# A change to a kernel

A Trainium2 kernel in raw Bass. Each change is traced through the code before it is run; then its result is given, and at the end why.

## The inputs

The reference program's inputs, by name, type and shape:

~~~text
r_item_his: int32 [512, 256]
r_seq_lens: int32 [512]
L0_rec_embedding: float32 [125000, 64]
L0_rec_gate_kernel: float32 [192, 256]
L0_rec_gate_bias: float32 [256]
L0_rec_cand_kernel: float32 [192, 128]
L0_rec_cand_bias: float32 [128]
~~~

## The kernel

This version passes the check below.

~~~python
import concourse.bass as bass
from concourse import mybir
from contextlib import ExitStack
F32 = mybir.dt.float32
F32R = mybir.dt.float32r
BF16 = mybir.dt.bfloat16
I32 = mybir.dt.int32
ALU = mybir.AluOpType
ACT = mybir.ActivationFunctionType
AX = mybir.AxisListType
P = 128
LANES = 2
HALF_STEPS = 2
QUAD_STEPS = 2 * HALF_STEPS
COLS = HALF_STEPS * LANES * P
HOLD = 2.0 ** 100
def gru_kernel(nc, item_his, seq_lens, embedding, gate_kernel, gate_bias, cand_kernel, cand_bias, out):
    B, T = item_his.shape
    N_ITEMS, D = embedding.shape
    H = cand_bias.shape[0]
    GROUPS = B // P
    assert GROUPS == 4 and H == P and 2 * D == P
    STEPS = 2 * T + 4 * QUAD_STEPS
    MASK_BLOCKS = -(-STEPS // P)
    REC = T + 2
    MAX_TURN = T // QUAD_STEPS + 1
    MAX_QUADS = MAX_TURN + T // QUAD_STEPS
    TURN_BITS = MAX_TURN.bit_length()
    QUAD_SHIFT = QUAD_STEPS.bit_length() - 1
    COPY_BITS = 4
    EARLY = 4 * HALF_STEPS
    assert EARLY <= 2 * QUAD_STEPS
    TURN_BLOCKS = -(-(MAX_QUADS + 2) // P)
    sorted_dram = nc.dram_tensor("sorted_dram", [B, REC], I32, kind="Internal").ap()
    ended_dram = nc.dram_tensor("ended_dram", [MASK_BLOCKS * P, LANES * P], BF16, kind="Internal").ap()
    turn_dram = nc.dram_tensor("turn_dram", [TURN_BLOCKS * P, LANES * P], I32, kind="Internal").ap()
    ctx = ExitStack()
    with ctx:
        def sb(name, shape, dt):
            return ctx.enter_context(nc.sbuf_tensor(name, shape, dt))
        def pb(name):
            return ctx.enter_context(nc.psum_tensor(name, [P, COLS], F32))
        def sem(name):
            return ctx.enter_context(nc.semaphore(name))
        len_row_i = sb("len_row_i", [P, B], I32)
        key_row = sb("key_row", [P, B], F32)
        number_row = sb("number_row", [P, B], F32)
        records = sb("records", [P, GROUPS, REC], I32)
        wrap = sb("wrap", [P, GROUPS, T], F32)
        number_col = sb("number_col", [P, GROUPS], F32)
        key_col = sb("key_col", [P, GROUPS], F32)
        above = sb("above", [P, GROUPS, B], F32)
        rank_f = sb("rank_f", [P, GROUPS], F32)
        ranked = sb("ranked", [P, GROUPS, REC], I32)
        items = sb("items", [P, LANES, STEPS], I32)
        shifted = sb("shifted", [P, LANES, STEPS], I32)
        early_items = sb("early_items", [P, LANES, EARLY], I32)
        turns_first = sb("turns_first", [P, LANES], I32)
        turn_col = sb("turn_col", [P, LANES], I32)
        turn_col_1 = sb("turn_col_1", [P, LANES], I32)
        turn_col_f = sb("turn_col_f", [P, LANES], F32)
        turn_bits = sb("turn_bits", [P, TURN_BITS, LANES], I32)
        before_turn = sb("before_turn", [P, LANES, T], I32)
        upper = sb("upper", [P, GROUPS], F32)
        place_f = sb("place_f", [P, GROUPS], F32)
        place_i = sb("place_i", [P, GROUPS], I32)
        to_place = sb("to_place", [P, GROUPS, B], BF16)
        len_wide = sb("len_wide", [P, GROUPS, P], BF16)
        early_f = sb("early_f", [P, GROUPS, EARLY + 1], F32)
        early_rest = sb("early_rest", [P, GROUPS, EARLY + 1], F32)
        early_part = sb("early_part", [P, GROUPS, 3, EARLY + 1], BF16)
        early_sum = sb("early_sum", [P, GROUPS, 3, EARLY + 1], F32)
        early = sb("early", [P, GROUPS, EARLY + 1], I32)
        mirror = sb("mirror", [P, GROUPS], F32)
        len_f = sb("len_f", [P, GROUPS], F32)
        ones = sb("ones", [P, P], F32)
        zeros = sb("zeros", [P, P], F32)
        ident = sb("ident", [P, P], F32)
        len_row = sb("len_row", [P, GROUPS, P], F32)
        len_up = sb("len_up", [P, GROUPS, P], I32)
        quad_row = sb("quad_row", [P, GROUPS, P], I32)
        turn_step = sb("turn_step", [P, LANES, P], F32)
        column_quads = sb("column_quads", [P, LANES, P], F32)
        most = sb("most", [P, 1], F32)
        counts = sb("counts", [P, 1 + LANES], I32)
        least = sb("least", [P, LANES], F32)
        second_end = sb("second_end", [P, LANES, P], F32)
        step_col = sb("step_col", [P, MASK_BLOCKS], F32)
        first_over = sb("first_over", [P, MASK_BLOCKS, LANES * P], F32)
        second_on = sb("second_on", [P, MASK_BLOCKS, LANES * P], F32)
        ended = sb("ended", [P, MASK_BLOCKS, LANES * P], BF16)
        turns = sb("turns", [P, TURN_BLOCKS, LANES * P], I32)
        w_x = sb("w_x", [P, 3 * H], F32)
        w_x_hi = sb("w_x_hi", [P, 3 * H], F32R)
        w_x_lo = sb("w_x_lo", [P, 3 * H], F32R)
        w_h = sb("w_h", [P, 3 * H], F32)
        bias_row = sb("bias_row", [1, 3 * H], F32)
        bias_rest = sb("bias_rest", [1, 2, 3 * H], F32)
        bias_part = sb("bias_part", [1, 4, 3 * H], BF16)
        bias_w = sb("bias_w", [4, 3 * H], BF16)
        turn_now = sb("turn_now", [P, LANES, P], I32)
        item_now = [sb(f"item_now{j}", [P, 4], I32) for j in range(2)]
        x_raw = [sb(f"x_raw{j}", [P, 4, D], F32) for j in range(2)]
        x_split = [sb(f"x_split{j}", [P, 4, 2, D], F32) for j in range(2)]
        x_parts = [sb(f"x_parts{j}", [P, COLS], F32R) for j in range(2)]
        aux = [sb(f"aux{j}", [4, COLS], BF16) for j in range(2)]
        h = [sb(f"h{l}", [P, P], F32) for l in range(LANES)]
        r_gate = [sb(f"r_gate{l}", [P, P], F32) for l in range(LANES)]
        u_gate = [sb(f"u_gate{l}", [P, P], F32) for l in range(LANES)]
        rh = [sb(f"rh{l}", [P, P], F32) for l in range(LANES)]
        fresh = [sb(f"fresh{l}", [P, P], F32) for l in range(LANES)]
        kept = [sb(f"kept{l}", [P, P], F32) for l in range(LANES)]
        cand = [sb(f"cand{l}", [P, P], F32) for l in range(LANES)]
        first_final = [sb(f"first_final{l}", [P, P], F32) for l in range(LANES)]
        final_rows = sb("final_rows", [P, GROUPS, H], F32)
        RC = [[pb(f"RC{l}{j}") for j in range(2)] for l in range(LANES)]
        U = [pb(f"U{l}") for l in range(LANES)]
        xT = [pb(f"xT{j}") for j in range(2)]
        s_in_len = sem("in_len")
        s_in_his = sem("in_his")
        s_in_w = sem("in_w")
        s_in_bias = sem("in_bias")
        s_bias_rows = sem("bias_rows")
        s_const = sem("const")
        s_pool = sem("pool_chain")
        s_dve = sem("dve_chain")
        s_w_hi = sem("w_x_hi_ready")
        s_w_lo = sem("w_x_lo_ready")
        s_ends = sem("ends_ready")
        s_cleared = sem("first_final_cleared")
        s_wrapped = sem("wrapped")
        s_bias_part = sem("bias_part_ready")
        s_bias_rest = sem("bias_rest_ready")
        s_scattered = sem("scattered")
        s_ranked = sem("ranked_landed")
        s_to_place = sem("to_place_ready")
        s_lens = sem("lens_spread")
        s_counts = sem("counts_ready")
        s_early_parts = sem("early_parts_ready")
        s_early = sem("early_items_ready")
        s_items = sem("items_ready")
        s_ended = sem("ended_ready")
        s_ended_out = sem("ended_stored")
        s_aux = sem("aux_ready")
        s_item_now = sem("item_now_ready")
        s_item_seen = sem("item_now_seen")
        s_x = [sem(f"x_landed{j}") for j in range(2)]
        s_end = [sem(f"ended_landed{j}") for j in range(2)]
        s_xT = sem("xT_ready")
        s_hi = sem("hi_ready")
        s_lo = sem("lo_ready")
        s_parts = sem("x_parts_ready")
        s_xu = sem("x_update_done")
        s_h = [sem(f"h_ready{l}") for l in range(LANES)]
        s_rpre = [sem(f"r_pre{l}") for l in range(LANES)]
        s_upre = [sem(f"u_pre{l}") for l in range(LANES)]
        s_cpre = [sem(f"c_pre{l}") for l in range(LANES)]
        s_r = [sem(f"r_gate{l}") for l in range(LANES)]
        s_u = [sem(f"u_gate{l}") for l in range(LANES)]
        s_c = [sem(f"c_ready{l}") for l in range(LANES)]
        s_rh = [sem(f"rh_ready{l}") for l in range(LANES)]
        s_kept = [sem(f"kept_ready{l}") for l in range(LANES)]
        s_fresh = [sem(f"fresh_ready{l}") for l in range(LANES)]
        s_zeroed = sem("turned_zeroed")
        s_turns = sem("turns_ready")
        s_turns_out = sem("turns_stored")
        s_turn = sem("turn_landed")
        s_turn_seen = sem("turn_seen")
        s_final = sem("final_transposed")
        s_rows = sem("first_rows_ready")
        s_rows_2 = sem("second_rows_ready")
        s_act = sem("act_table")
        s_out = sem("out_stored")
        s_loads_over = sem("loads_over")
        block = ctx.enter_context(nc.Block())
        def pair(lane):
            return slice(lane * HALF_STEPS * P, (lane + 1) * HALF_STEPS * P)
        def r_col(step):
            return slice(step * P, (step + 1) * P)
        def c_col(step):
            return r_col(HALF_STEPS + step)
        def quads(eng):
            eng.wait_ge(s_counts, 1)
            return eng.value_load(counts[0:1, 0:1], min_val=1, max_val=MAX_QUADS)
        def wrap_items(eng, link, g):
            his = records[:, g, 0:T]
            link(eng.tensor_scalar(wrap[:, g, :], his, 0.0, float(N_ITEMS), ALU.is_lt, ALU.mult))
            link(eng.tensor_tensor(wrap[:, g, :], wrap[:, g, :], his, ALU.add))
            return eng.tensor_scalar(his, wrap[:, g, :], 0.0, float(N_ITEMS - 1), ALU.max, ALU.min)
        @block.sync
        def _(sp):
            lens_1 = seq_lens.rearrange("(o b) -> o b", o=1)
            sp.dma_start(len_row_i[:, :], lens_1.to_broadcast([P, B])).then_inc(s_in_len, 16)
            sp.dma_start(records[:, :, T], seq_lens.rearrange("(p g) -> p g", g=GROUPS),
                         allow_slow_non_contiguous=True).then_inc(s_in_len, 16)
            sp.dma_start(records[:, :, 0:T], item_his.rearrange("(p g) t -> p g t", g=GROUPS)).then_inc(s_in_his, 16)
            for half in range(2):
                rows = slice(half * D, half * D + D)
                sp.dma_start(w_x[rows, 0:2 * H], gate_kernel[0:D, :]).then_inc(s_in_w, 16)
                sp.dma_start(w_x[rows, 2 * H:3 * H], cand_kernel[0:D, :]).then_inc(s_in_w, 16)
            sp.dma_start(w_h[:, 0:2 * H], gate_kernel[D:D + H, :]).then_inc(s_in_w, 16)
            sp.dma_start(w_h[:, 2 * H:3 * H], cand_kernel[D:D + H, :]).then_inc(s_in_w, 16)
            sp.dma_start(bias_row[:, 0:2 * H], gate_bias.rearrange("(o b) -> o b", o=1)).then_inc(s_in_bias, 16)
            sp.dma_start(bias_row[:, 2 * H:3 * H], cand_bias.rearrange("(o b) -> o b", o=1)).then_inc(s_in_bias, 16)
            sp.wait_ge(s_scattered, 16 * GROUPS)
            sp.dma_start(ranked[:, :, :], sorted_dram.rearrange("(g p) c -> p g c", p=P)).then_inc(s_ranked, 16)
            sp.wait_ge(s_bias_part, 3)
            sp.wait_ge(s_const, 7)
            for row in range(4):
                sp.dma_start(bias_w[row:row + 1, :], bias_part[0:1, row, :]).then_inc(s_bias_rows, 16)
            def store_ended(blk):
                sp.dma_start(ended_dram[blk * P:(blk + 1) * P, :], ended[:, blk, :]).then_inc(s_ended_out, 16)
            def store_turns(blk):
                sp.wait_ge(s_turns, blk + 1)
                sp.dma_start(turn_dram[blk * P:(blk + 1) * P, :], turns[:, blk, :]).then_inc(s_turns_out, 16)
            def load_turn(quad):
                row = turn_dram[bass.ds(quad, 1), :]
                sp.dma_start(turn_now[:, :, :].rearrange("p l b -> p (l b)"),
                             row.to_broadcast([P, LANES * P])).then_inc(s_turn, 16)
            def load_ended(j, first_step):
                rows = ended_dram[bass.ds(first_step, HALF_STEPS), :].rearrange("s (l b) -> l s b", l=LANES)
                sp.dma_start(aux[j][3:4, :].rearrange("o (l s b) -> o l s b", l=LANES, b=P),
                             rows.unsqueeze(0)).then_inc(s_end[j], 16)
            sp.wait_ge(s_ended, 1)
            store_ended(0)
            store_turns(0)
            sp.wait_ge(s_aux, 1)
            sp.wait_ge(s_ended_out, 16)
            load_ended(0, 0)
            load_ended(1, HALF_STEPS)
            sp.wait_ge(s_turns_out, 16)
            load_turn(1)
            for blk in range(1, TURN_BLOCKS):
                store_turns(blk)
            for blk in range(1, MASK_BLOCKS):
                sp.wait_ge(s_ended, blk + 1)
                store_ended(blk)
            n = quads(sp)
            sp.wait_ge(s_ended_out, 16 * MASK_BLOCKS)
            sp.wait_ge(s_turns_out, 16 * TURN_BLOCKS)
            with sp.Fori(0, n) as q:
                for j in range(2):
                    sp.wait_ge(s_xu, 2 * q + j + 1)
                    load_ended(j, q * QUAD_STEPS + QUAD_STEPS + j * HALF_STEPS)
                sp.wait_ge(s_zeroed, q + 1)
                load_turn(q + 2)
            sp.wait_ge(s_end[0], 16 * n + 16)
            sp.wait_ge(s_end[1], 16 * n + 16)
            sp.wait_ge(s_turn, 16 * n + 16)
            sp.sem_inc(s_loads_over, 1)
        @block.gpsimd
        def _(pool):
            nc.gpsimd.iota(number_row[:, :], pattern=[[1, B]], base=0, channel_multiplier=0,
                           allow_small_or_imprecise_dtypes=True).then_inc(s_const, 1)
            nc.gpsimd.iota(number_col[:, :], pattern=[[1, GROUPS]], base=0, channel_multiplier=GROUPS,
                           allow_small_or_imprecise_dtypes=True).then_inc(s_const, 1)
            nc.gpsimd.iota(records[:, :, T + 1], pattern=[[1, GROUPS]], base=0,
                           channel_multiplier=GROUPS).then_inc(s_const, 1)
            chain = [0]
            def link(ins):
                chain[0] += 1
                ins.then_inc(s_pool, 1)
                pool.wait_ge(s_pool, chain[0])
            link(nc.gpsimd.memset(ident[:, :], 0.0))
            nc.gpsimd.affine_select(out=ident[:, :], in_=ident[:, :], compare_op=ALU.not_equal, fill=1.0,
                                    base=0, pattern=[[-1, P]], channel_multiplier=1).then_inc(s_const, 1)
            nc.gpsimd.memset(zeros[:, :], 0.0)
            nc.gpsimd.memset(ones[:, :], 1.0).then_inc(s_const, 1)
            nc.gpsimd.iota(step_col[:, :], pattern=[[P, MASK_BLOCKS]], base=0, channel_multiplier=1,
                           allow_small_or_imprecise_dtypes=True).then_inc(s_const, 1)
            for j in range(2):
                last = nc.gpsimd.memset(aux[j][:, :], 1.0)
            last.then_inc(s_aux, 1)
            nc.gpsimd.memset(items[:, :, :].rearrange("p l s -> p (l s)"), 0)
            nc.gpsimd.memset(shifted[:, :, :].rearrange("p l s -> p (l s)"), 0).then_inc(s_const, 1)
            link(nc.gpsimd.memset(bias_part[0:1, 3, :], 0.0))
            link(nc.gpsimd.memset(bias_part[0:1, 3, H:2 * H], HOLD))
            for l in range(LANES):
                last = nc.gpsimd.memset(first_final[l][:, :], 0.0)
            last.then_inc(s_cleared, 1)
            nc.gpsimd.memset(h[0][:, :], 0.0).then_inc(s_h[0], 1)
            nc.gpsimd.memset(kept[1][:, :], 0.0)
            nc.gpsimd.memset(u_gate[1][:, :], 1.0)
            nc.gpsimd.memset(cand[1][:, :], 0.0).then_inc(s_c[1], 1)
            for g in range(GROUPS):
                pool.wait_ge(s_wrapped, g + 1)
                pool.indirect_dma_start(sorted_dram[:, :], bass.IndirectOffsetOnAxis(place_i[:, g:g + 1], 0),
                                        records[:, g, :], None).then_inc(s_scattered, 16)
            def gather(j, k, table, first_step):
                now = nc.gpsimd.tensor_copy(item_now[j][:, :].rearrange("p (l s) -> p l s", l=LANES),
                                            table[:, :, bass.ds(first_step, HALF_STEPS)])
                now.then_inc(s_item_now, 1)
                pool.wait_ge(s_item_now, k + 1)
                pool.sem_inc(s_item_seen, 1)
                for c in range(4):
                    pool.indirect_dma_start(x_raw[j][:, c, :], None, embedding[:, :],
                                            bass.IndirectOffsetOnAxis(item_now[j][:, c:c + 1], 0)).then_inc(s_x[j], 16)
            for i, before in enumerate((bias_row[:, :], bias_rest[:, 0, :])):
                pool.wait_ge(s_bias_part, i + 1)
                link(nc.gpsimd.tensor_tensor(bias_rest[:, i, :], before, bias_part[0:1, i, :], ALU.subtract))
                pool.sem_inc(s_bias_rest, 1)
            pool.wait_ge(s_early, 1)
            gather(0, 0, early_items, 0)
            gather(1, 1, early_items, HALF_STEPS)
            pool.wait_ge(s_lo, 1)
            gather(0, 2, early_items, 2 * HALF_STEPS)
            pool.wait_ge(s_lo, 2)
            gather(1, 3, early_items, 3 * HALF_STEPS)
            n = quads(pool)
            pool.wait_ge(s_items, 1)
            with pool.Fori(0, n) as q:
                for j in range(2):
                    pool.wait_ge(s_lo, 2 * q + j + 3)
                    gather(j, 2 * q + j + 4, items, q * QUAD_STEPS + (j + 4) * HALF_STEPS)
            pool.wait_ge(s_x[1], 64 * n + 128)
            pool.sem_inc(s_loads_over, 1)
            for g in range(GROUPS):
                if g < LANES:
                    pool.wait_ge(s_rows, g + 1)
                else:
                    pool.wait_ge(s_rows_2, g + 1 - LANES)
                pool.indirect_dma_start(out[:, :], bass.IndirectOffsetOnAxis(ranked[:, g, T + 1:T + 2], 0),
                                        final_rows[:, g, :], None).then_inc(s_out, 16)
            pool.wait_ge(s_out, 16 * GROUPS)
        @block.tensor
        def _(pe):
            for g in range(GROUPS):
                pe.wait_ge(s_to_place, g + 1)
                last = nc.tensor.matmul(xT[1][:, :], len_wide[:, g, :], to_place[:, g, :],
                                        start=g == 0, stop=g == GROUPS - 1)
            last.then_inc(s_lens, 1)
            for to in range(GROUPS):
                cols = slice(to * 3 * (EARLY + 1), (to + 1) * 3 * (EARLY + 1))
                if to == 0:
                    pe.wait_ge(s_early_parts, 1)
                for g in range(GROUPS):
                    last = nc.tensor.matmul(xT[0][:, cols], to_place[:, g, to * P:(to + 1) * P], early_part[:, g, :, :].rearrange("p t c -> p (t c)"),
                                            start=to + g == 0, stop=True, skip_group_check=True)
            last.then_inc(s_lens, 1)
            pe.wait_ge(s_bias_rows, 64)
            pe.wait_ge(s_w_lo, 1)
            n = quads(pe)
            def transposes(j, lane):
                for c in range(lane * HALF_STEPS, (lane + 1) * HALF_STEPS):
                    rows = x_split[j][:, c, :, :].rearrange("b t d -> b (t d)")
                    last = nc.tensor.transpose(xT[j][:, c * P:(c + 1) * P], rows, ident[:, :])
                return last
            def x_side(out_cols, gate, lane, j, start):
                w = slice(gate * H, (gate + 1) * H)
                nc.tensor.matmul(out_cols, w_x_hi[:, w], x_parts[j][:, pair(lane)], start=start, stop=False,
                                 skip_group_check=True)
                nc.tensor.matmul(out_cols, w_x_lo[:, w], x_parts[j][:, pair(lane)], start=False, stop=False,
                                 skip_group_check=True)
                return nc.tensor.matmul(out_cols, bias_w[:, w], aux[j][:, pair(lane)], start=False, stop=False,
                                        skip_group_check=True)
            def x_reset(j, lane):
                return x_side(RC[lane][j][:, 0:HALF_STEPS * P], 0, lane, j, True)
            def x_candidate(j, lane):
                return x_side(RC[lane][j][:, HALF_STEPS * P:], 2, lane, j, False)
            def x_update(j, lane):
                return x_side(U[lane][:, 0:HALF_STEPS * P], 1, lane, j, True)
            def x_wait(j, k, ended_landed):
                pe.wait_ge(s_parts, LANES * k + LANES)
                pe.wait_ge(s_end[j], ended_landed)
            def recur(out_cols, gate, operand):
                w = slice(gate * H, (gate + 1) * H)
                return nc.tensor.matmul(out_cols, w_h[:, w], operand, start=False, stop=True, skip_group_check=True)
            def reset(j, step, lane, s):
                pe.wait_ge(s_h[lane], s + 1)
                recur(RC[lane][j][:, r_col(step)], 0, h[lane][:, :]).then_inc(s_rpre[lane], 1)
            def update(step, lane):
                recur(U[lane][:, r_col(step)], 1, h[lane][:, :]).then_inc(s_upre[lane], 1)
            def candidate(j, step, lane, s):
                pe.wait_ge(s_rh[lane], s + 1)
                recur(RC[lane][j][:, c_col(step)], 2, rh[lane][:, :]).then_inc(s_cpre[lane], 1)
            for k in range(2):
                pe.wait_ge(s_lo, k + 1)
                transposes(k, 0)
                transposes(k, 1).then_inc(s_xT, 1)
            x_wait(0, 0, 16)
            for l in range(LANES):
                x_reset(0, l)
                x_candidate(0, l)
            reset(0, 0, 0, 0)
            with pe.Fori(0, n) as q:
                for j in range(2):
                    i = 1 - j
                    k = 2 * q + j
                    s = q * QUAD_STEPS + j * HALF_STEPS
                    x_update(j, 0)
                    update(0, 0)
                    candidate(j, 0, 0, s)
                    x_wait(i, k + 1, (q + j + 1) * 16)
                    x_reset(i, 0)
                    reset(j, 0, 1, s)
                    x_update(j, 1).then_inc(s_xu, 1)
                    update(0, 1)
                    pe.wait_ge(s_lo, k + 3)
                    transposes(j, 0)
                    reset(j, 1, 0, s + 1)
                    candidate(j, 0, 1, s)
                    update(1, 0)
                    transposes(j, 1).then_inc(s_xT, 1)
                    x_reset(i, 1)
                    candidate(j, 1, 0, s + 1)
                    x_candidate(i, 0)
                    reset(j, 1, 1, s + 1)
                    update(1, 1)
                    x_candidate(i, 1)
                    reset(i, 0, 0, s + 2)
                    candidate(j, 1, 1, s + 1)
            pe.wait_ge(s_zeroed, n)
            pe.wait_ge(s_parts, LANES * (2 * n + 2))
            for l in range(LANES):
                nc.tensor.transpose(xT[0][:, l * P:(l + 1) * P], first_final[l][:, :], ident[:, :]).then_inc(s_final, 1)
            for l in range(LANES):
                pe.wait_ge(s_h[l], n * QUAD_STEPS + 1)
                nc.tensor.transpose(xT[1][:, l * P:(l + 1) * P], h[l][:, :], ident[:, :]).then_inc(s_final, 1)
        @block.scalar
        def _(act):
            def high_part(j, k, landed, transposed):
                act.wait_ge(s_x[j], landed)
                act.wait_ge(s_xT, transposed)
                nc.scalar.copy(x_split[j][:, :, 0, :].bitcast(F32R), x_raw[j][:, :, :]).then_inc(s_hi, 1)
            def operand(j, lane, k):
                act.wait_ge(s_xT, k + 1)
                nc.scalar.copy(x_parts[j][:, pair(lane)], xT[j][:, pair(lane)]).then_inc(s_parts, 1)
            def reset(j, step, lane, s):
                act.wait_ge(s_rpre[lane], s + 1)
                nc.scalar.activation(r_gate[lane][:, :], RC[lane][j][:, r_col(step)], ACT.Sigmoid).then_inc(s_r[lane], 1)
            def update(step, lane, s):
                act.wait_ge(s_upre[lane], s + 1)
                nc.scalar.activation(u_gate[lane][:, :], U[lane][:, r_col(step)], ACT.Sigmoid).then_inc(s_u[lane], 1)
            def candidate(j, step, lane, s):
                act.wait_ge(s_cpre[lane], s + 1)
                nc.scalar.activation(cand[lane][:, :], RC[lane][j][:, c_col(step)], ACT.Tanh).then_inc(s_c[lane], 1)
            act.wait_ge(s_const, 5)
            nc.scalar.activation(r_gate[0][:, 0:1], ones[:, 0:1], ACT.Sigmoid).then_inc(s_act, 1)
            act.wait_ge(s_in_w, 96)
            nc.scalar.copy(w_x_hi[:, :], w_x[:, :]).then_inc(s_w_hi, 1)
            act.wait_ge(s_in_bias, 32)
            for i, rest in enumerate((bias_row[:, :], bias_rest[:, 0, :], bias_rest[:, 1, :])):
                if i:
                    act.wait_ge(s_bias_rest, i)
                nc.scalar.copy(bias_part[0:1, i, :], rest).then_inc(s_bias_part, 1)
            n = quads(act)
            high_part(0, 0, 64, 0)
            high_part(1, 1, 64, 0)
            for k in range(2):
                for lane in range(LANES):
                    operand(k, lane, k)
            high_part(0, 2, 128, 1)
            reset(0, 0, 0, 0)
            with act.Fori(0, n) as q:
                for j in range(2):
                    i = 1 - j
                    k = 2 * q + j
                    s = q * QUAD_STEPS + j * HALF_STEPS
                    update(0, 0, s)
                    candidate(j, 0, 0, s)
                    high_part(i, k + 3, (q + j + 2) * 64, k + 2)
                    reset(j, 0, 1, s)
                    update(0, 1, s)
                    reset(j, 1, 0, s + 1)
                    candidate(j, 0, 1, s)
                    update(1, 0, s + 1)
                    operand(j, 0, k + 2)
                    candidate(j, 1, 0, s + 1)
                    operand(j, 1, k + 2)
                    reset(j, 1, 1, s + 1)
                    update(1, 1, s + 1)
                    reset(i, 0, 0, s + 2)
                    candidate(j, 1, 1, s + 1)
            act.wait_ge(s_final, LANES)
            for l in range(LANES):
                nc.scalar.copy(final_rows[:, l, :], xT[0][:, l * P:(l + 1) * P]).then_inc(s_rows, 1)
        @block.vector
        def _(dve):
            chain = [0]
            def link(ins):
                chain[0] += 1
                ins.then_inc(s_dve, 1)
                dve.wait_ge(s_dve, chain[0])
            dve.wait_ge(s_in_len, 32)
            dve.wait_ge(s_const, 3)
            top = float(T)
            for g_len, g_num, key in ((len_row_i[:, :], number_row[:, :], key_row[:, :]),
                                      (records[:, :, T], number_col[:, :], key_col[:, :])):
                link(nc.vector.tensor_scalar(key, g_len, top, 0.0, ALU.min, ALU.max))
                if g_len.shape[1] == GROUPS:
                    link(nc.vector.tensor_copy(early_f[:, :, EARLY], key))
                link(nc.vector.scalar_tensor_tensor(key, key, float(B), g_num, ALU.mult, ALU.subtract))
            for g in range(GROUPS):
                last = nc.vector.tensor_scalar(above[:, g, :], key_row[:, :], key_col[:, g:g + 1], None, ALU.is_gt,
                                               ALU.add, accum_out=rank_f[:, g:g + 1])
            link(last)
            link(nc.vector.tensor_scalar(upper[:, :], rank_f[:, :], float(B // 2), None, ALU.is_ge))
            link(nc.vector.tensor_scalar(mirror[:, :], rank_f[:, :], -2.0, float(B + B // 2 - 1), ALU.mult, ALU.add))
            link(nc.vector.tensor_tensor(mirror[:, :], mirror[:, :], upper[:, :], ALU.mult))
            nc.vector.tensor_tensor(place_i[:, :], rank_f[:, :], mirror[:, :], ALU.add)
            nc.vector.tensor_tensor(place_f[:, :], rank_f[:, :], mirror[:, :], ALU.add)
            dve.wait_ge(s_in_his, 16)
            for g in range(GROUPS):
                wrap_items(nc.vector, link, g).then_inc(s_wrapped, 1)
            dve.wait_ge(s_wrapped, GROUPS)
            dve.wait_ge(s_const, 6)
            link(nc.vector.tensor_copy(early_f[:, :, 0:EARLY], records[:, :, 0:EARLY]))
            for g in range(GROUPS):
                nc.vector.tensor_scalar(len_wide[:, g, :], ones[:, :], early_f[:, g, EARLY:EARLY + 1], None, ALU.mult)
                nc.vector.tensor_scalar(to_place[:, g, :], number_row[:, :], place_f[:, g:g + 1], None,
                                        ALU.is_equal).then_inc(s_to_place, 1)
            link(nc.vector.tensor_copy(early_part[:, :, 0, :], early_f[:, :, :]))
            link(nc.vector.tensor_tensor(early_rest[:, :, :], early_f[:, :, :], early_part[:, :, 0, :], ALU.subtract))
            link(nc.vector.tensor_copy(early_part[:, :, 1, :], early_rest[:, :, :]))
            nc.vector.tensor_tensor(early_part[:, :, 2, :], early_rest[:, :, :], early_part[:, :, 1, :],
                                    ALU.subtract).then_inc(s_early_parts, 1)
            dve.wait_ge(s_w_hi, 1)
            nc.vector.tensor_tensor(w_x_lo[:, :], w_x[:, :], w_x_hi[:, :].bitcast(F32),
                                    ALU.subtract).then_inc(s_w_lo, 1)
            dve.wait_ge(s_lens, 1)
            first, second = slice(0, LANES), slice(LANES, 2 * LANES)
            spread = xT[1][:, :].rearrange("p (g b) -> p g b", g=GROUPS)
            nc.vector.tensor_scalar(len_up[:, first, :], spread[:, first, :], float(QUAD_STEPS), None, ALU.add)
            nc.vector.tensor_scalar(len_up[:, second, :], spread[:, second, :], float(QUAD_STEPS - 1), None, ALU.add)
            link(nc.vector.tensor_copy(len_row[:, :, :], spread))
            dve.wait_ge(s_lens, 2)
            link(nc.vector.tensor_copy(early_sum[:, :, :, :], xT[0][:, 0:GROUPS * 3 * (EARLY + 1)].rearrange(
                "p (g t c) -> p g t c", g=GROUPS, t=3)))
            link(nc.vector.tensor_tensor(early_rest[:, :, :], early_sum[:, :, 1, :], early_sum[:, :, 2, :], ALU.add))
            link(nc.vector.tensor_tensor(early[:, :, :], early_rest[:, :, :], early_sum[:, :, 0, :], ALU.add))
            nc.vector.tensor_copy(early_items[:, :, :], early[:, first, 0:EARLY])
            link(nc.vector.tensor_scalar(turn_col_1[:, :], early[:, first, EARLY], QUAD_SHIFT, None,
                                         ALU.logical_shift_right))
            nc.vector.tensor_scalar(turn_col[:, :], turn_col_1[:, :], 1.0, None, ALU.add)
            link(nc.vector.tensor_scalar(turns_first[:, :], turn_col_1[:, :], 0.0, None, ALU.is_equal))
            nc.vector.copy_predicated(early_items[:, :, QUAD_STEPS:],
                                      turns_first[:, :].unsqueeze(2).to_broadcast([P, LANES, EARLY - QUAD_STEPS]),
                                      early[:, second, 0:EARLY - QUAD_STEPS]).then_inc(s_early, 1)
            for k in range(TURN_BITS):
                nc.vector.tensor_scalar(turn_bits[:, k, :], turn_col[:, :], k, 1,
                                        ALU.logical_shift_right, ALU.bitwise_and)
            link(nc.vector.tensor_scalar(turn_col_f[:, :], turn_col[:, :], float(QUAD_STEPS), None, ALU.mult))
            for l in range(LANES):
                link(nc.vector.tensor_scalar(before_turn[:, l, :], number_row[:, 0:T], turn_col_f[:, l:l + 1], None, ALU.is_lt))
            link(nc.vector.tensor_scalar(quad_row[:, :, :], len_up[:, :, :], QUAD_SHIFT, None, ALU.logical_shift_right))
            turn_row = quad_row[:, first, :]
            nc.vector.tensor_scalar(turn_step[:, :, :], turn_row, float(QUAD_STEPS), None, ALU.mult)
            link(nc.vector.tensor_tensor(column_quads[:, :, :], turn_row, quad_row[:, second, :], ALU.add))
            nc.vector.reduce_max(most[:, :], column_quads[:, :, :], AX.XY)
            link(nc.vector.tensor_reduce(least[:, :], turn_row, AX.X, ALU.min))
            nc.vector.tensor_scalar(counts[:, 1:1 + LANES], least[:, :], -1.0, None, ALU.add)
            nc.vector.tensor_copy(counts[:, 0:1], most[:, :]).then_inc(s_counts, 1)
            nc.vector.tensor_tensor(second_end[:, :, :], len_row[:, second, :], turn_step[:, :, :],
                                    ALU.add).then_inc(s_ends, 1)
            dve.wait_ge(s_ends, 1)
            def ended_blocks(begin, end):
                for stage in range(3):
                    for blk in range(begin, end):
                        now = step_col[:, blk:blk + 1]
                        over, on = first_over[:, blk, :], second_on[:, blk, :]
                        if stage == 0:
                            last = nc.vector.tensor_scalar(over, len_row[:, first, :].rearrange("p l b -> p (l b)"),
                                                           now, None, ALU.is_le)
                        elif stage == 1:
                            last = nc.vector.scalar_tensor_tensor(on, turn_step[:, :, :].rearrange("p l b -> p (l b)"),
                                                                  now, over, ALU.is_le, ALU.subtract)
                        else:
                            nc.vector.scalar_tensor_tensor(ended[:, blk, :],
                                                           second_end[:, :, :].rearrange("p l b -> p (l b)"),
                                                           now, on, ALU.is_le, ALU.subtract).then_inc(s_ended, 1)
                    if stage < 2:
                        link(last)
            def turns_block(blk):
                nc.vector.tensor_scalar(turns[:, blk, :].rearrange("p (l b) -> p l b", l=LANES), turn_row,
                                        step_col[:, blk:blk + 1], None, ALU.is_equal).then_inc(s_turns, 1)
            def low_part(j, k):
                dve.wait_ge(s_hi, k + 1)
                nc.vector.tensor_tensor(x_split[j][:, :, 1, :], x_raw[j][:, :, :], x_split[j][:, :, 0, :],
                                        ALU.subtract).then_inc(s_lo, 1)
            ended_blocks(0, 1)
            for blk in range(TURN_BLOCKS):
                turns_block(blk)
            ended_blocks(1, 2)
            low_part(0, 0)
            ended_blocks(2, MASK_BLOCKS)
            dve.wait_ge(s_ranked, 16)
            dve.wait_ge(s_const, 7)
            src, reach = ranked[:, second, 0:T], T
            for k in range(TURN_BITS):
                shift = QUAD_STEPS << k
                bit = turn_bits[:, k, :].unsqueeze(2)
                if k < COPY_BITS:
                    dst = items if k % 2 == (COPY_BITS - 1) % 2 else shifted
                    link(nc.vector.tensor_copy(dst[:, :, 0:reach], src[:, :, 0:reach]))
                    link(nc.vector.copy_predicated(dst[:, :, shift:shift + reach], bit.to_broadcast([P, LANES, reach]),
                                                   src[:, :, 0:reach]))
                    src = dst
                else:
                    to = min(STEPS, reach + shift)
                    while to > shift:
                        begin = max(shift, (to - 1) // shift * shift)
                        link(nc.vector.copy_predicated(items[:, :, begin:to], bit.to_broadcast([P, LANES, to - begin]),
                                                       items[:, :, begin - shift:to - shift]))
                        to = begin
                reach = min(STEPS, reach + shift)
                if k == 1:
                    low_part(1, 1)
                if k == TURN_BITS - 2:
                    low_part(0, 2)
            nc.vector.copy_predicated(items[:, :, 0:T], before_turn[:, :, :], ranked[:, first, 0:T]).then_inc(s_items, 1)
            dve.wait_ge(s_cleared, 1)
            def reset(lane, s):
                dve.wait_ge(s_r[lane], s + 1)
                nc.vector.tensor_tensor(rh[lane][:, :], r_gate[lane][:, :], h[lane][:, :],
                                        ALU.mult).then_inc(s_rh[lane], 1)
            def keep(lane, s):
                dve.wait_ge(s_u[lane], s + 1)
                nc.vector.tensor_tensor(kept[lane][:, :], u_gate[lane][:, :], h[lane][:, :],
                                        ALU.mult).then_inc(s_kept[lane], 1)
            def put_away(lane, s):
                dve.wait_ge(s_h[lane], s + 1)
                dve.sem_inc(s_turn_seen, 1)
                nc.vector.copy_predicated(first_final[lane][:, :], turn_now[:, lane, :], h[lane][:, :])
            def drop(lane, s):
                dve.wait_ge(s_kept[lane], s + 1)
                dve.sem_inc(s_turn_seen, 1)
                return nc.vector.copy_predicated(kept[lane][:, :], turn_now[:, lane, :], zeros[:, :])
            def blend(lane, count):
                dve.wait_ge(s_c[lane], count)
                nc.vector.scalar_tensor_tensor(fresh[lane][:, :], u_gate[lane][:, :], 1.0, cand[lane][:, :],
                                               ALU.subtract, ALU.mult).then_inc(s_fresh[lane], 1)
            def new_state(lane, count):
                dve.wait_ge(s_fresh[lane], count)
                nc.vector.tensor_tensor(h[lane][:, :], kept[lane][:, :], fresh[lane][:, :],
                                        ALU.subtract).then_inc(s_h[lane], 1)
            n = quads(dve)
            lane_0_begins, lane_1_begins = (
                dve.value_load(counts[0:1, 1 + l:2 + l], min_val=0, max_val=MAX_TURN - 1) for l in range(LANES))
            def quad(q, turning):
                for j in range(2):
                    for step in range(HALF_STEPS):
                        s = q * QUAD_STEPS + j * HALF_STEPS + step
                        last = j == 1 and step == HALF_STEPS - 1
                        reset(0, s)
                        blend(1, s + 1)
                        new_state(1, s + 1)
                        keep(0, s)
                        if last:
                            dve.wait_ge(s_turn, 16 * q + 16)
                            dve.sem_inc(s_turn_seen, 1)
                            for lane in turning:
                                put_away(lane, s)
                            if 0 in turning:
                                ins = drop(0, s)
                                if 1 not in turning:
                                    ins.then_inc(s_zeroed, 1)
                        blend(0, s + 1)
                        new_state(0, s + 1)
                        reset(1, s)
                        keep(1, s)
                        if last and 1 in turning:
                            drop(1, s).then_inc(s_zeroed, 1)
                        if j != step:
                            low_part(1 - j, 2 * q + j + 3)
                        if last and not turning:
                            dve.sem_inc(s_zeroed, 1)
            with dve.If(lane_1_begins > 0):
                with dve.Fori(0, lane_1_begins) as q:
                    quad(q, ())
            with dve.If(lane_0_begins > lane_1_begins):
                with dve.Fori(lane_1_begins, lane_0_begins) as q:
                    quad(q, (1,))
            quad(lane_0_begins, (1, 0))
            with dve.If(n > lane_0_begins + 1):
                with dve.Fori(lane_0_begins + 1, n) as q:
                    quad(q, (0,))
            blend(1, n * QUAD_STEPS + 1)
            new_state(1, n * QUAD_STEPS + 1)
            dve.wait_ge(s_final, GROUPS)
            for l in range(LANES):
                nc.vector.tensor_copy(final_rows[:, LANES + l, :], xT[1][:, l * P:(l + 1) * P]).then_inc(s_rows_2, 1)
_INS = ["r_item_his", "r_seq_lens", "L0_rec_embedding", "L0_rec_gate_kernel", "L0_rec_gate_bias",
        "L0_rec_cand_kernel", "L0_rec_cand_bias"]
def kernel(**inputs):
    import numpy as _np
    import concourse.bacc as _bacc
    from concourse import mybir as _mybir
    from concourse.bass_utils import run_bass_kernel_spmd as _run
    nc = _bacc.Bacc("TRN2", target_bir_lowering=False, num_devices=1)
    arrays, args = {}, []
    for name in _INS:
        a = _np.ascontiguousarray(inputs[name])
        arrays[f"in_{name}_dram"] = a
        args.append(nc.dram_tensor(f"in_{name}_dram", a.shape, _mybir.dt.from_np(a.dtype), kind="ExternalInput").ap())
    shape = (inputs["r_item_his"].shape[0], inputs["L0_rec_cand_bias"].shape[0])
    args.append(nc.dram_tensor("out_0_dram", shape, _mybir.dt.float32, kind="ExternalOutput").ap())
    gru_kernel(nc, *args)
    r = _run(nc, [arrays], core_ids=[0])
    return r.results[0]["out_0_dram"]
~~~

## The check

Each version is built for the chip and then run in the instruction-level simulator with its race detector on. The run must end, and the outputs must be finite and agree with the reference within bounds. A version can fail by a data race, a semaphore race, a deadlock, NaN or inf, wrong values, a read of memory that it has not written, or a refusal by the build. The simulator fills memory that was never written with NaN and refuses most reads of bytes that still belong to an earlier tile.

## Change 1, to the kernel above

~~~diff
--- before.py
+++ after.py
@@ -161,7 +161,7 @@
         s_rh = [sem(f"rh_ready{l}") for l in range(LANES)]
         s_kept = [sem(f"kept_ready{l}") for l in range(LANES)]
         s_fresh = [sem(f"fresh_ready{l}") for l in range(LANES)]
-        s_zeroed = sem("turned_zeroed")
+        s_turned = sem("turns_made")
         s_turns = sem("turns_ready")
         s_turns_out = sem("turns_stored")
         s_turn = sem("turn_landed")
@@ -229,7 +229,7 @@
             load_ended(0, 0)
             load_ended(1, HALF_STEPS)
             sp.wait_ge(s_turns_out, 16)
-            load_turn(1)
+            load_turn(0)
             for blk in range(1, TURN_BLOCKS):
                 store_turns(blk)
             for blk in range(1, MASK_BLOCKS):
@@ -242,8 +242,8 @@
                 for j in range(2):
                     sp.wait_ge(s_xu, 2 * q + j + 1)
                     load_ended(j, q * QUAD_STEPS + QUAD_STEPS + j * HALF_STEPS)
-                sp.wait_ge(s_zeroed, q + 1)
-                load_turn(q + 2)
+                sp.wait_ge(s_turned, q + 1)
+                load_turn(q + 1)
             sp.wait_ge(s_end[0], 16 * n + 16)
             sp.wait_ge(s_end[1], 16 * n + 16)
             sp.wait_ge(s_turn, 16 * n + 16)
@@ -279,7 +279,8 @@
                 last = nc.gpsimd.memset(first_final[l][:, :], 0.0)
             last.then_inc(s_cleared, 1)
             nc.gpsimd.memset(h[0][:, :], 0.0).then_inc(s_h[0], 1)
-            nc.gpsimd.memset(kept[1][:, :], 0.0)
+            for l in range(LANES):
+                nc.gpsimd.memset(kept[l][:, :], 0.0).then_inc(s_kept[l], 1)
             nc.gpsimd.memset(u_gate[1][:, :], 1.0)
             nc.gpsimd.memset(cand[1][:, :], 0.0).then_inc(s_c[1], 1)
             for g in range(GROUPS):
@@ -409,7 +410,7 @@
                     x_candidate(i, 1)
                     reset(i, 0, 0, s + 2)
                     candidate(j, 1, 1, s + 1)
-            pe.wait_ge(s_zeroed, n)
+            pe.wait_ge(s_h[0], n * QUAD_STEPS + 1)
             pe.wait_ge(s_parts, LANES * (2 * n + 2))
             for l in range(LANES):
                 nc.tensor.transpose(xT[0][:, l * P:(l + 1) * P], first_final[l][:, :], ident[:, :]).then_inc(s_final, 1)
@@ -621,8 +622,8 @@
                 dve.wait_ge(s_h[lane], s + 1)
                 dve.sem_inc(s_turn_seen, 1)
                 nc.vector.copy_predicated(first_final[lane][:, :], turn_now[:, lane, :], h[lane][:, :])
-            def drop(lane, s):
-                dve.wait_ge(s_kept[lane], s + 1)
+            def drop(lane, count):
+                dve.wait_ge(s_kept[lane], count)
                 dve.sem_inc(s_turn_seen, 1)
                 return nc.vector.copy_predicated(kept[lane][:, :], turn_now[:, lane, :], zeros[:, :])
             def blend(lane, count):
@@ -636,41 +637,46 @@
             n = quads(dve)
             lane_0_begins, lane_1_begins = (
                 dve.value_load(counts[0:1, 1 + l:2 + l], min_val=0, max_val=MAX_TURN - 1) for l in range(LANES))
-            def quad(q, turning):
+            def quad(q, turning, last_of_1=False):
                 for j in range(2):
                     for step in range(HALF_STEPS):
                         s = q * QUAD_STEPS + j * HALF_STEPS + step
-                        last = j == 1 and step == HALF_STEPS - 1
+                        begins = j == 0 and step == 0
+                        ends = j == 1 and step == HALF_STEPS - 1
                         reset(0, s)
+                        if ends:
+                            dve.wait_ge(s_turn, 16 * q + 32)
+                            dve.sem_inc(s_turn_seen, 1)
                         blend(1, s + 1)
+                        if begins:
+                            dve.wait_ge(s_turn, 16 * q + 16)
+                            if 1 in turning:
+                                drop(1, s + 1).then_inc(s_turned, 1)
+                            else:
+                                dve.sem_inc(s_turned, 1)
+                        if ends and 0 in turning:
+                            put_away(0, s)
                         new_state(1, s + 1)
+                        if ends and 1 in turning:
+                            put_away(1, s)
                         keep(0, s)
-                        if last:
-                            dve.wait_ge(s_turn, 16 * q + 16)
-                            dve.sem_inc(s_turn_seen, 1)
-                            for lane in turning:
-                                put_away(lane, s)
-                            if 0 in turning:
-                                ins = drop(0, s)
-                                if 1 not in turning:
-                                    ins.then_inc(s_zeroed, 1)
+                        if ends and 0 in turning:
+                            drop(0, s + 2)
                         blend(0, s + 1)
                         new_state(0, s + 1)
                         reset(1, s)
                         keep(1, s)
-                        if last and 1 in turning:
-                            drop(1, s).then_inc(s_zeroed, 1)
+                        if ends and last_of_1:
+                            drop(1, s + 2)
                         if j != step:
                             low_part(1 - j, 2 * q + j + 3)
-                        if last and not turning:
-                            dve.sem_inc(s_zeroed, 1)
             with dve.If(lane_1_begins > 0):
                 with dve.Fori(0, lane_1_begins) as q:
                     quad(q, ())
             with dve.If(lane_0_begins > lane_1_begins):
                 with dve.Fori(lane_1_begins, lane_0_begins) as q:
                     quad(q, (1,))
-            quad(lane_0_begins, (1, 0))
+            quad(lane_0_begins, (0, 1), last_of_1=True)
             with dve.If(n > lane_0_begins + 1):
                 with dve.Fori(lane_0_begins + 1, n) as q:
                     quad(q, (0,))
~~~

### Trace

1. The hunks in order.
- `s_zeroed` is replaced by `s_turned`.
- Sync queue: the first load becomes `load_turn(0)`. The loop waits `s_turned >= q + 1`, then issues `load_turn(q + 1)` into `turn_now`.
- Pool: `kept[0]` and `kept[1]` are both cleared, each clear adding 1 to `s_kept[l]`.
- PE tail: the wait becomes `s_h[0] >= n * QUAD_STEPS + 1`.
- `drop` takes a count on `s_kept[lane]`.
- `quad`: lane 1's drop moves to the first step of the quad, between `blend(1, s + 1)` and `new_state(1, s + 1)`. The put-aways and lane 0's drop stay in the last step, reordered. `last_of_1` adds a final lane 1 drop.
- The middle call becomes `quad(lane_0_begins, (0, 1), last_of_1=True)`.

2. Are the turn rows the right ones? `load_turn(0)` gives `s_turn` = 16, and quad 0 step 0 waits 16·0 + 16. `s_turned` then reaches 1, the sync queue loads row 1, and the end of quad 0 waits 32. In quad 5, step 0 waits 96 (row 5) and the end waits 112 (row 6). The last quad n−1 ends on 16n + 16, the total of 1 + n loads. Row 0 was stored by block 0, before `s_turns_out >= 16`. It is all zero, since `len_up` adds 4 to the first lengths and every turn is at least 1. Counts and contents agree.

3. Can the sync queue wait for ever? Its per-quad wait is met at step 0 of that quad by a drop or by `sem_inc`, on every path of `quad`. Step 0 needs only the previous load. The two `s_xu` waits before it in the sync loop come from PE in the first and second half of quad q, and DVE needs row q+1 only in its last step. `x_update(1, 1)` of quad q needs `reset(1, 0, 1, s)`, thus `h[1]` at count 4q+3, which `new_state` makes at step 2, before the last step. No cycle.

4. Does a load overwrite a row still being read? Row q is read at the end of quad q−1 by the put-aways and `drop(0, ...)`, then by `drop(1, ...)` at step 0 of quad q, whose increment releases the load. Where lane 1 does not turn, the release is `dve.sem_inc(s_turned, 1)`, a sequencer action that does not itself show completion. Between the earlier `drop(0, s + 2)` and it stands `new_state(0, s + 1)` with its wait on `s_fresh[0]`, incremented by a blend issued after the drop. The Trainium skill calls the VectorE queue strict FIFO, so that blend's completion follows the drop's. The `last_of_1` drop is likewise followed by the next quad's `blend(1, ...)` and a wait on its increment only after `sem_inc`; but `reset(0, s)` and `blend(1, s + 1)` wait on ScalarE results that descend from `h[0]` and from `rh[1]`, not from that drop. In that stretch `low_part` does not come after it (j == step), so this release is thinner than the others: a possible hazard, weaker in practice because of the engine work between.

5. Do the new `s_kept` counts fit? Pool gives 1; keep of step s raises it to s + 2. `drop(0, s + 2)` and the `last_of_1` drop follow keep of step s: exact. `drop(1, s + 1)` at step 0 has keeps through s−1: 1 + s, and for s = 0 it is 1 from Pool. Pool's clear of `kept[0]` precedes the clear of `cand[1]` that raises `s_c[1]`, and `blend(1, 1)` waits for that before `keep(0, 0)` writes. Closed.

6. Are the put-aways ordered? `put_away(0, s)` waits `s_h[0] >= s + 1`, already met by the state before step s. `put_away(1, s)` waits `s_h[1] >= s + 1`, which the `new_state(1, s + 1)` just ahead increments. Each turned column has a hold step at its quad's end, so both states are final. For PE, `h[0]` at 4n + 1 comes from the last `new_state(0)`, after every put-away in the in-order queue. Closed.

7. Lane 1's drop at step 0 of a quad with 1 in `turning`. The sequence is now:
`blend(1, s + 1)` → `s_fresh[1]` becomes s + 1;
wait `s_turn`; wait `s_kept[1] >= s + 1`;
`copy_predicated(kept[lane][:, :], turn_now[:, lane, :], zeros[:, :])` → `s_turned`;
`new_state(1, s + 1)`: `dve.wait_ge(s_fresh[lane], count)`, then reads `kept[1]`.
Does any wait stand between the write of `kept[1]` and its read? `new_state` waits only for `s_fresh[1] >= s + 1`, given by the blend issued before the drop. With q = 3, s = 12: the blend makes `s_fresh[1]` = 13, and the wait for 13 can pass while the drop still runs. `s_turned` is waited on only by the sync queue. `put_away` does not intervene, since `ends` is false at step 0.

8. Did the former order have such a wait? The old `drop(1, s)` ended the quad; the next step issued `blend(1, ...)` after it, and `new_state` waited for that blend, whose completion follows the drop's. Moving the drop past the blend took this ordering away. The other drops still have a blend between: `drop(0, s + 2)` precedes `blend(0, s + 1)`, and the `last_of_1` drop precedes the next quad's `blend(1, ...)`.

9. Does the same engine's order suffice? The Trainium skill, on VectorE, states that the DRAIN does not make a same-engine read-after-write safe: the tail of a tile just written was read stale when no semaphore stood between two consecutive ops. Here writer and reader are adjacent VectorE ops over all of `kept[1]`. The kernel elsewhere orders each such pair by `link` or a dedicated semaphore.

10. Is the pair always reached? `quad(lane_0_begins, (0, 1), last_of_1=True)` stands outside any `If`, so its step 0 always issues this drop, even if its mask selects nothing. The unordered pair exists on every run.

11. Weighing: counts, rows and progress hold, so neither a hang nor a wrong row is expected. The certain fault is the unwaited write-then-read of `kept[1]` between the step 0 drop and `new_state(1, s + 1)`; the thin release in step 4 is secondary. The forecast is that the race detector reports a data race on `kept1`.

Verdict before the run: it fails with a data race (chance of passing: 5 in 100).

### Result

The version failed with a data race.

~~~text
RaceCondition: Single-core race (core 0)
READ(kept1) without proper synchronization with prior op WRITE(kept1) which is DVE instruction #1131, but this READ is only synchronized with DVE instructions through #1130.
Prior Instruction I-1058 : DVE CopyPredicated out=[dt.float32@kept1_set:[[128, 128], [1, 128]]] in=[dt.int32@turn_now_set+128:[[256, 128], [1, 128]], dt.float32@zeros_set:[[128, 128], [1, 128]]]  update:S[turns_made]++1
Current Instruction I-1060 : DVE TensorTensor wait:S[fresh_ready1]>=R[DVE_tmp_1045] out=[dt.float32@h1_set:[[128, 128], [1, 128]]] in=[dt.float32@kept1_set:[[128, 128], [1, 128]], dt.float32@fresh1_set:[[128, 128], [1, 128]]] op=AluOpType.subtract  update:S[h_ready1]++1
~~~

## Trying a fix

Step 7 found it: instruction I-1058 is the step 0 `drop(1, s + 1)`, writing `kept1`, and I-1060 is `new_state(1, s + 1)`, waiting only on `fresh_ready1`. The synchronized point #1130 precedes drop #1131; step 4's thin `s_turned` release needs mending too.

~~~diff
--- before.py
+++ after.py
@@ -648,11 +648,12 @@
                             dve.wait_ge(s_turn, 16 * q + 32)
                             dve.sem_inc(s_turn_seen, 1)
+                        if begins and 1 in turning:
+                            dve.wait_ge(s_turn, 16 * q + 16)
+                            drop(1, s + 1).then_inc(s_turned, 1)
                         blend(1, s + 1)
-                        if begins:
+                        if begins and 1 not in turning:
                             dve.wait_ge(s_turn, 16 * q + 16)
-                            if 1 in turning:
-                                drop(1, s + 1).then_inc(s_turned, 1)
-                            else:
-                                dve.sem_inc(s_turned, 1)
+                            dve.wait_ge(s_fresh[1], s + 1)
+                            dve.sem_inc(s_turned, 1)
                         if ends and 0 in turning:
                             put_away(0, s)
~~~

The blend now follows the drop, so the `s_fresh[1]` wait in `new_state` covers the write of `kept[1]`. Without a lane 1 drop, waiting for the blend before `sem_inc` also covers the preceding quad's `last_of_1` read of `turn_now`. Counts stay the same, and both added orderings depend only on earlier work, so no new cycle is expected. The remaining risk is another race in the reordered last step, hidden until now. Chance of passing: 88 in 100.

The patched version passed the check.

The run confirms that the patched order passes the check; it was not run on a chip. Moving the drop cures the fault. The drop stays in step 0, and the blend now stands behind the drop's waits for `s_turn` and `s_kept[1]`. The `s_fresh[1]` wait is more order than needed, and no run tested it alone. "step 4's thin `s_turned` release needs mending too" is false: the sync loop's `s_xu` wait already holds the load back.

## Why change 1 failed

The rule comes from the Trainium skill: program order on VectorE does not make a same-engine read after a write safe. Before the change a later blend, on a FIFO engine, supplied the awaited count.

Whether a chip would read stale bytes here is not shown (not run). The same page reports stale reads measured on trn2 where the next VectorE op took a `[P,1]` statistic as its scalar operand or copied the tail of the tile just written; a semaphore or one intervening op removed them. Here `new_state` reads `kept[1]` from its first column on, which is neither of those cases.

The trace in hindsight. Step 7 decided it, and steps 8 and 9 supply the lost protection and the rule. Step 4 is false where it finds a possible hazard, and step 11 where it calls that release secondary.

Step 4 treats `dve.sem_inc(s_turned, 1)` as all that holds back the next `load_turn` until the `last_of_1` drop has read `turn_now`. The sync loop also waits for `s_xu` at 2q + 2 before that load. By step 3 this needs `h[1]` at count 4q + 3, from the `new_state` at step 2 of the quad, which awaits a blend issued after that drop on a FIFO engine. The load therefore cannot overtake the drop, and the patched version's `dve.wait_ge(s_fresh[1], s + 1)` repeats an order that the failing version already had.

To carry over. When a write on VectorE is moved past the instruction whose semaphore its reader awaits, check that the reader still awaits a count that comes from the write itself, from a later instruction that the engine executes (a bare `sem_inc` is not one), or from work ordered after either, or that an explicit drain stands between the write and its reader.
